# A change to a kernel

A Trainium2 kernel in Tile. Each change is traced through the code before it is run; then its result is given, and at the end why.

## The inputs

From the reference program:

~~~python
kernel_name = 'mk_conv_seq_d1_conv_nchw512_10f044'
def setup_inputs(seed: int = 0):
    np.random.seed(seed)
    _w = jnp.asarray
    def _rec_inputs():
        import jax
        import jax.numpy as jnp
        _gk = jax.random.key(seed)
        x = 7.22e-05 + 1 * jax.random.normal(jax.random.fold_in(_gk, 1), (16, 512, 32, 32), jnp.float32)
        return x
    x = _rec_inputs()
    def _L0_conv_setup():
        import jax, jax.numpy as jnp
        import numpy as np
        NUM_HEADS = 4
        NUM_GROUPS = 8
        EPS = 1e-05
        key = jax.random.key(seed)
        ks = jax.random.split(key, 4)
        b, c, h, w = (16, 512, 32, 32)
        x = jax.random.normal(ks[0], (b, c, h, w), dtype=jnp.float32)
        norm_gamma = jnp.ones((c,), dtype=jnp.float32)
        norm_beta = jnp.zeros((c,), dtype=jnp.float32)
        qkv_w = jax.random.normal(ks[1], (3 * c, c), dtype=jnp.float32) * c ** (-0.5)
        qkv_b = jnp.zeros((3 * c,), dtype=jnp.float32)
        proj_w = jax.random.normal(ks[2], (c, c), dtype=jnp.float32) * c ** (-0.5)
        proj_b = jnp.zeros((c,), dtype=jnp.float32)
        return {'x': x, 'norm_gamma': norm_gamma, 'norm_beta': norm_beta, 'qkv_w': qkv_w, 'qkv_b': qkv_b, 'proj_w': proj_w, 'proj_b': proj_b}
    _L0_conv_all = _L0_conv_setup()
    _L0_conv_in = {k: v for k, v in _L0_conv_all.items() if k in ('norm_gamma', 'norm_beta', 'qkv_w', 'qkv_b', 'proj_w', 'proj_b', )}
    del _L0_conv_all
    return {
        "x": x,
        "L0_conv_norm_gamma": _L0_conv_in["norm_gamma"],
        "L0_conv_norm_beta": _L0_conv_in["norm_beta"],
        "L0_conv_qkv_w": _L0_conv_in["qkv_w"],
        "L0_conv_qkv_b": _L0_conv_in["qkv_b"],
        "L0_conv_proj_w": _L0_conv_in["proj_w"],
        "L0_conv_proj_b": _L0_conv_in["proj_b"],
    }
~~~

## The kernel

This version passes the check below. Parts that the changes do not touch are left out, as marked.

~~~python
import heapq
import math
from contextlib import ExitStack, nullcontext
import concourse.bass as bass
import concourse.tile as tile
from concourse import mybir
from concourse.bass import ds, ts
from concourse.masks import make_identity
from concourse._compat import with_exitstack
F32 = mybir.dt.float32
F32R = mybir.dt.float32r
I32 = mybir.dt.int32
AF = mybir.ActivationFunctionType
ALU = mybir.AluOpType
AX = mybir.AxisListType
P = 128
HEADS = 4
GROUPS = 8
EPS = 1e-5
BLK = 32
HALF = 512
C12 = 4096.0
DOWN = 1.0 - 2.0**-13
UP = 1.0 + 1.0 / C12
SEED = -C12 / (C12 + 1.0)
LIMIT = 1e20
def plain(t):
    return t.bitcast(F32)
class Norm:
    def __init__(self, nc, gn, ps, avg, neghalf, gamma, beta, ncc, n, tags=("acc", "acc")):
        self.tags = tags
        self.nc, self.gn, self.ps, self.avg, self.neghalf = nc, gn, ps, avg, neghalf
        self.gamma, self.beta, self.ncc, self.n = gamma, beta, ncc, n
        self.pin = lambda ins: ins
    def chunk(self, mv, x, c):
        for step in self.chunk_steps(mv, x, c):
            step()
    def chunk_steps(self, mv, x, c):
        nc = self.nc
        st = self.gn.tile([P, self.n // HALF, 6], F32, tag="st", name="st")
        def half(h):
            return nc.vector.bn_stats(st[:, h, :], x[:, ts(h, HALF)])
        def whole():
            return nc.vector.bn_aggr(mv[:, c, :], st.rearrange("p h s -> p (h s)"))
        return [lambda h=h: half(h) for h in range(self.n // HALF)] + [whole]
    def group(self, mv, first=0):
        for step in self.group_steps(mv, first):
            step()
        return self.result
    def group_steps(self, mv, first=0, sign=1.0):
        nc, gn, k = self.nc, self.gn, mv.shape[1]
        t = {}
        def tile_(n):
            t[n] = gn.tile([P, k], F32, tag=n, name=n)
            return t[n]
        def bank(n):
            tag = self.tags[n == "pv"]
            t[n] = self.ps.tile([P, HALF], F32, tag=tag, name=n)[:, :k]
            return t[n]
        def scale():
            ins = nc.vector.tensor_mul(tile_("sc"), t["rstd"], self.gamma[:, first : first + k])
            self.result = t["mu"], t["sc"]
            return ins
        return [
            lambda: nc.tensor.matmul(bank("pm"), self.avg, mv[:, :, 0], start=True, stop=True),
            lambda: nc.vector.tensor_sub(tile_("d"), mv[:, :, 0], t["pm"]),
            lambda: nc.vector.tensor_mul(tile_("d2"), t["d"], t["d"]),
            lambda: nc.vector.tensor_add(tile_("vv"), t["d2"], mv[:, :, 1]),
            lambda: nc.vector.tensor_scalar_mul(tile_("mu"), t["pm"], sign),
            lambda: nc.tensor.matmul(bank("pv"), self.avg, t["vv"], start=True, stop=True),
            lambda: nc.vector.tensor_scalar_add(tile_("ve"), t["pv"], EPS),
            lambda: nc.gpsimd.tensor_tensor(
                tile_("rstd"), t["ve"], self.neghalf[:, :k], ALU.pow
            ),
            scale,
        ]
    def shift(self, mu, sc, first=0):
        nc, k = self.nc, mu.shape[1]
        t = self.gn.tile([P, k], F32, tag="t", name="t")
        self.pin(nc.vector.tensor_mul(t, mu, sc))
        sh = self.gn.tile([P, k], F32, tag="sh", name="sh")
        self.pin(nc.vector.tensor_sub(sh, self.beta[:, first : first + k], t))
        return sh
    def apply(self, xn, x, sc, sh, c, on_scalar):
        i = slice(c, c + 1)
        if on_scalar:
            return self.nc.scalar.activation(
                xn, x, AF.Identity, bias=sh[:, i], scale=sc[:, i]
            )
        return self.nc.vector.tensor_scalar(xn, x, sc[:, i], sh[:, i], ALU.mult, ALU.add)
# ... lines 91 to 103 left out
):
    nc = tc.nc
    B, C, N = x.shape
    NCC = C // P
    NH2 = N // HALF
    NB = N // P
    GC = C // GROUPS
    SCALE = 1.0 / math.sqrt(C // HEADS)
    assert C // HEADS == P and P % GC == 0 and GC % 32 == 0 and NCC == 4 and NH2 == 2
    dims = (B, C, N, NCC, NH2, NB, GC, SCALE)
    const = ctx.enter_context(tc.tile_pool(name="const", bufs=1))
    avg = const.tile([P, P], F32, name="avg")
    neghalf = const.tile([P, NCC], F32, name="neghalf")
    gamma_sb = const.tile([P, NCC], F32, name="gamma_sb")
    beta_sb = const.tile([P, NCC], F32, name="beta_sb")
    qkb_sb = const.tile([P, 2 * NCC], F32, name="qkb_sb")
    vb_sb = const.tile([P, NCC], F32, name="vb_sb")
    projb_sb = const.tile([P, NCC], F32, name="projb_sb")
    flag = const.tile([1, 1], I32, name="flag")
# ... lines 123 to 126 left out
    redo = nc.values_load(flag[0:1, 0:1], min_val=0, max_val=1,
                          skip_runtime_bounds_check_because="a comparison's result: 0 or 1")
    with tc.If(redo > 0, label="redo"):
        with ExitStack() as general:
            general_path(general, tc, x, sources, out, consts, dims)
class Job:
    def __init__(self, name, needs, first, second, finish, passes, whole=False):
        self.name, self.needs, self.whole = name, needs, whole
        self.first, self.second, self.finish = first, second, finish
        self.cost = 2 * (0.857 if whole else 3 * 0.227) * passes
WHOLE_COST, MAIN_COST, CROSS_COST = 2 * 0.857, 4 * 0.227, 2 * 0.227
PARTS = (0, 1)
FOLLOW = ((2, 3), (3, 4), (0, 5), (4, 6), (1, 7), (5, 8), (6, 9), (7, 10))
ORDER = ((1,), (6,), (7,), (5, 3), (4,), (2,))
FACTOR_A = {1: "a11", 2: "a12", 3: "s4", 4: "a22", 5: "s1", 6: "s2", 7: "s3"}
FACTOR_B = {1: "b11", 2: "b21", 3: "b22", 4: "t4", 5: "t1", 6: "t2", 7: "t3"}
SUMS_A = (("s1", "+", "a21", "a22"), ("s2", "-", "s1", "a11"), ("s3", "-", "a11", "a21"),
          ("s4", "-", "a12", "s2"))
SUMS_B = {"t1": ("b12", "b11"), "t2": ("b22", "t1"), "t3": ("b22", "b12"), "t4": ("t2", "b21")}
def fast_path(ctx, tc, x, sources, out, consts, flag, dims):
    nc = tc.nc
    B, C, N, NCC, NH2, NB, GC, SCALE = dims
    gamma, beta, qkv_wT, qk_b, v_b, proj_wT, proj_b = sources
    avg, neghalf, gamma_sb, beta_sb, qkb_sb, vb_sb, projb_sb = consts
    DRAM, PSUM = bass.MemoryType.DRAM, bass.MemoryType.PSUM
    KAPPA = SCALE * UP**3
    KC = NCC // 2
    PAIRS = NB // 2
    PRODUCTS = [p for some in ORDER for p in some]
    one = ctx.enter_context(tc.tile_pool(name="one", bufs=1))
    big = ctx.enter_context(tc.tile_pool(name="big", bufs=53))
    lpool = ctx.enter_context(tc.tile_pool(name="l", bufs=1))
    gn = ctx.enter_context(tc.tile_pool(name="gn", bufs=2))
    dpool = ctx.enter_context(tc.tile_pool(name="rows", bufs=4, space=DRAM))
    kept = ctx.enter_context(tc.tile_pool(name="kept", bufs=1, space=DRAM))
    ps = ctx.enter_context(tc.tile_pool(name="ps", bufs=3, space=PSUM))
    ps_o = ctx.enter_context(tc.tile_pool(name="ps_o", bufs=1, space=PSUM))
    latest = {}
    def pin(ins):
        latest[ins.ins.engine] = tc.keep_in_program_order(ins)
        return ins
    act, dve, pool, sp, pe = nc.scalar, nc.vector, nc.gpsimd, nc.sync, nc.tensor
    def title(*key):
        return "_".join(map(str, key))
    def whole_tile(name, dtype=F32):
        return big.tile([P, N], dtype, tag="big", name=name)
    def two_banks(name):
        return ps.tile([P, N], F32, tag="acc", name=name)
    done = set()
    def three(*key):
        return [whole_tile(title(*key, i), F32R) for i in range(3)]
    def part_steps(t, a, side, on_scalar, key):
        h, s, r = t
        hf, sf = plain(h), plain(s)
        def upper():
            if on_scalar:
                pin(act.mul(h, a(), DOWN))
            else:
                pin(dve.tensor_scalar_mul(h, a(), DOWN))
        def last():
            pin(dve.scalar_tensor_tensor(r, sf, -C12, hf, ALU.mult, ALU.add))
            done.add(key)
        if side == "x":
            return [upper, lambda: pin(dve.tensor_sub(s, a(), hf)), last]
# ... lines 191 to 194 left out
    def parts(key, a, side, on_scalar=False):
        t = three(*key)
        return t, part_steps(t, a, side, on_scalar, key)
    kept_w, wt, raw_w = {}, {}, {}
    for key in [("qk", p) for p in PRODUCTS] + [(k, i) for k in ("v", "proj") for i in range(2)]:
        for i in range(3):
            n = title("kept", *key, i)
            kept_w[key, i] = kept.tile([P, N], F32, tag=n, name=n)
    def new_w(b, key):
        wt[b, key] = three("w", b, *key)
    def load_w(b, key):
        t = wt[b, key] = [None] * 3
        for i in (1, 0, 2):
            t[i] = whole_tile(title("w", b, *key, i), F32R)
            pin(sp.dma_start(plain(t[i]), kept_w[key, i]))
        for k in range(2):
            done.add(("w", b, key, k))
    def load_raw(key, t):
        site, i = key
        raw_w[key] = t
        for k in range(2):
            m, u = 2 * i + k, t[:, ts(k, HALF)]
            if site == "v":
                pin(sp.dma_start(u, qkv_wT[ts(m, P), 2 * C : 3 * C]))
            else:
                pin(sp.dma_start(
                    u.rearrange("p (c n) -> p c n", c=NCC),
                    proj_wT.rearrange("(c p) n -> p c n", p=P)[:, :, ts(m, P)],
                ))
# ... lines 224 to 237 left out
    def factor_sums(g):
        def sum_(to, sign, i, j):
            f = dve.tensor_add if sign == "+" else dve.tensor_sub
            to, i, j = (raw_w[n][:, ts(g, HALF)] for n in (to, i, j))
            pin(f(to, i, j))
        return [lambda s=s: sum_(*s) for s in SUMS_A]
    def make_w(b, key, k, on_scalar=True):
        if (b, key) not in wt:
            new_w(b, key)
        w = [t[:, ts(k, HALF)] for t in wt[b, key]]
        source = raw_w[FACTOR_A[key[1]] if key[0] == "qk" else key][:, ts(k, HALF)]
        return part_steps(w, lambda: source, "w", on_scalar, ("w", b, key, k))
    def keep_w(b, key):
        for i in range(3):
            pin(pool.dma_start(kept_w[key, i], plain(wt[b, key][i])))
    raw_b, part_b, qkr, qp, kp, vs, vp, os_, op = {}, {}, {}, {}, {}, {}, {}, {}, {}
    def qk_job(b, p, g):
        key, name = ("qk", p), FACTOR_B[p]
        def a(k, c, w):
            return wt[b, key][k][:, ds(g * HALF + (w * KC + c) * P, P)]
        def moving(k, c):
            return part_b[b, name][k][:, ts(c, HALF)]
        def first():
            return [(w, a(1, c, w), moving(2, c)) for w in range(2) for c in range(KC)]
        def second():
            return [(w, a(k, c, w), moving(k // 2, c))
                    for w in range(2) for c in range(KC) for k in (0, 2)]
        def finish(banks):
            if p == PRODUCTS[0]:
                for w in range(2):
                    for h in (2 * g, 2 * g + 1):
                        qkr[b, w, h] = whole_tile(title("qk", b, w, h))
            for w in range(2):
                add(banks[:, ts(w, HALF)], w)
            done.add(("qk", b, p, g))
        def add(bank, w):
            c11, c12 = (qkr[b, w, 2 * g][:, ts(i, HALF)] for i in range(2))
            c21, c22 = (qkr[b, w, 2 * g + 1][:, ts(i, HALF)] for i in range(2))
            m = w * HEADS + 2 * g
            if p == 1:
                pin(act.activation(c11, bank, AF.Identity, bias=qkb2[:, m : m + 1]))
            elif p == 6:
                pin(dve.tensor_add(c12, bank, c11))
            elif p == 7:
                i = 2 * g + w
                pin(dve.scalar_tensor_tensor(
                    c21, bank, qkb_step[:, i : i + 1], c12, ALU.add, ALU.add
                ))
            elif p == 5:
                pin(dve.tensor_add(c22, bank, c21))
                pin(dve.tensor_add(c12, bank, c12))
            elif p == 3:
                pin(dve.tensor_add(c12, bank, c12))
            elif p == 4:
                pin(dve.tensor_sub(c21, c21, bank))
            else:
                pin(dve.tensor_add(c11, bank, c11))
        return Job(("qk", b, p, g), [("w", b, key, g), ("xp", b, name)], first, second, finish, KC)
    def whole_qk_job(b, w, h):
        m, g = w * HEADS + h, h // 2
        def weights(c):
            t = raw_w[f"a{h % 2 + 1}{c // KC + 1}"]
            return t[:, ds(g * HALF + (w * KC + c % KC) * P, P)]
        def second():
            return [(half, weights(c), x_of(b, c, half)) for half in range(NH2)
                    for c in range(NCC)]
        def finish(banks):
            qkr[b, w, h] = whole_tile(title("qk", b, w, h))
            pin(act.activation(qkr[b, w, h], banks, AF.Identity, bias=qkb2[:, m : m + 1],
                               scale=1.0 / UP))
            done.add(("qkw", b, w, h))
# ... lines 309 to 311 left out
    def load_again(b, m):
        again[b, m] = whole_tile(title("y", b, m))
        pin(pool.dma_start(again[b, m], x[b, ts(m, P), :]))
    def proj_job(b, m):
        key = ("proj", m // 2)
        def w(k, c):
            return wt[b + 1, key][k][:, ds(m % 2 * HALF + c * P, P)]
        def first():
            return [(i, w(1, c), op[b, c][2][:, ts(i, HALF)]) for i in range(2) for c in range(NCC)]
        def second():
            return [(i, w(k, c), op[b, c][k // 2][:, ts(i, HALF)])
                    for i in range(2) for c in range(NCC) for k in (0, 2)]
        def finish(banks):
            assert ("pb", m) in done
            t = again.pop((b, m))
            pin(dve.scalar_tensor_tensor(t, banks, pb2[:, m : m + 1], t, ALU.add, ALU.add))
            pin(pool.dma_start(out[b, ts(m, P), :], t))
        return Job(("proj", b, m), [("w", b + 1, key, m % 2)] + [("op", b, c) for c in range(NCC)],
                   first, second, finish, NCC)
    def v_job(b, pair):
        whole = b == 0
        def w(k, c):
            return wt[b, ("v", c // 2)][k][:, ts(c % 2, HALF)]
        half = pair // (PAIRS // 2)
        def block(c):
            return f"b{c // KC + 1}{half + 1}"
        def at_(c, i):
            return ds(c % KC * HALF + (2 * pair + i) % (NB // 2) * P, P)
        def first():
            return [(i, part_b[b, block(c)][2][:, at_(c, i)], w(1, c))
                    for i in range(2) for c in range(NCC)]
        def second():
            if whole:
                return [(i, raw_b[b, block(c)][:, at_(c, i)], raw_w["v", c // 2][:, ts(c % 2, HALF)])
                        for i in range(2) for c in range(NCC)]
            return [(i, part_b[b, block(c)][k // 2][:, at_(c, i)], w(k, c))
                    for i in range(2) for c in range(NCC) for k in (0, 2)]
        def finish(banks):
            vs[b, pair] = whole_tile(title("v", b, pair))
            scale = 1.0 if whole else UP
            pin(act.mul(vs[b, pair], banks, scale if 2 * pair in PARTS else scale / UP))
            done.add(("v", b, pair))
        needs = [("xn", b, c, half) for c in range(NCC)] if whole else [
            k for c in range(NCC) for k in (("w", b, ("v", c // 2), c % 2), ("xp", b, block(c)))]
        return Job(("v", b, pair), needs, first, second, finish, NCC, whole)
    def v_parts(b, pair):
        assert ("v", b, pair) in done
        vp[b, pair], steps = parts(("vp", b, pair), lambda: vs[b, pair], "w", True)
        return steps
    pt, pp, tot = {}, {}, {}
    def score_job(b, h, j):
        def finish(banks):
            pt[b, h, j] = whole_tile(title("p", b, h, j))
            pin(act.activation(pt[b, h, j], banks, AF.Exp, scale=KAPPA))
            done.add(("p", b, h, j))
        def first():
            return [(i, kp[b, h][1][:, ts(j, P)], qp[b, h][2][:, ts(i, HALF)]) for i in range(2)]
        def second():
            return [(i, kp[b, h][k][:, ts(j, P)], qp[b, h][k // 2][:, ts(i, HALF)])
                    for i in range(2) for k in (0, 2)]
        return Job(("att", b, h, j), [("qp", b, h), ("kp", b, h)], first, second, finish, 1)
    def p_parts(b, h, j):
        assert ("p", b, h, j) in done
        pp[b, h, j], steps = parts(("pp", b, h, j), lambda: pt[b, h, j], "x", True)
        return steps
    po, cross = {}, {}
    def v_of(b, h, j, k=None):
        t = vs[b, j // 2] if k is None else vp[b, j // 2][k]
        return t[:, ds(j % 2 * HALF + h * P, P)]
    def weighted_sum(b, h, j):
        head = [j for j, _ in FOLLOW]
        if j == head[0]:
            po[h] = ps_o.tile([P, N], F32, tag="o", name=title("po", b, h))
        if j in PARTS:
            assert ("pp", b, h, j) in done and ("vp", b, j // 2) in done, (b, h, j)
        for i in range(NH2):
            half = ts(i, HALF)
            if j in PARTS:
                for k in (0, 2):
                    pin(pe.matmul(po[h][:, half], v_of(b, h, j, k), pp[b, h, j][k // 2][:, half],
                                  start=False, stop=False, skip_group_check=True))
            else:
                pin(pe.matmul(po[h][:, half], v_of(b, h, j), pt[b, h, j][:, half],
                              start=(j == head[0]), stop=(j == head[-1]), skip_group_check=True))
            if j == head[-1]:
                if i == 0:
                    os_[b, h] = whole_tile(title("o", b, h))
                pin(act.copy(os_[b, h][:, half], po[h][:, half]))
        if j == head[-1]:
            t = cross[b, h] = two_banks(title("cross", b, h))
            for i in range(NH2):
                for n, j in enumerate(PARTS):
                    pin(pe.matmul(t[:, ts(i, HALF)], v_of(b, h, j, 1),
                                  pp[b, h, j][2][:, ts(i, HALF)], start=(n == 0),
                                  stop=(n == len(PARTS) - 1), skip_group_check=True))
            done.add(("po", b, h))
    def join(b, h):
        assert ("po", b, h) in done
        o = os_[b, h]
        pin(dve.scalar_tensor_tensor(o, cross.pop((b, h)), SEED, o, ALU.mult, ALU.add))
        done.add(("o_", b, h))
    def by_transfers(b, h):
        return b < B - 1 or h < HEADS - 2
    def running_sum(b, h, j):
        t = pt[b, h, j]
        assert all(("pp", b, h, i) in done for i in PARTS), (b, h, j)
        if by_transfers(b, h):
            pin(pool.dma_start(pt[b, h, j % 2], t, accum_op=ALU.add))
            return
        if j == 2:
            tot[b, h] = pt[b, h, 0]
            pin(dve.tensor_add(tot[b, h], pt[b, h, 0], pt[b, h, 1]))
        pin(dve.tensor_add(tot[b, h], tot[b, h], t))
        if j == NB - 1 and (b, h) != (B - 1, HEADS - 1):
            denominators(b, h)
    def sum_of_two(b, h):
        tot[b, h] = pt[b, h, 0]
        pin(dve.tensor_add(tot[b, h], pt[b, h, 0], pt[b, h, 1]))
        denominators(b, h)
    spans = one.tile([BLK, B * HEADS], F32, name="spans")
    rinv = {}
    def sums_over_keys(b, h):
        turned = whole_tile(f"tt_{b}_{h}")
        pin(dve.transpose(turned, tot.pop((b, h))))
        part = lpool.tile([P, N // BLK], F32, tag="part", name=f"part_{b}_{h}")
        pin(dve.tensor_reduce(part, turned.rearrange("p (c m) -> p c m", m=BLK), AX.X, ALU.add))
        l = lpool.tile([BLK, 4, BLK], F32, tag="l", name=f"l_{b}_{h}")
        pin(dve.tensor_add(l[:, 0, :], part[ts(0, BLK), :], part[ts(1, BLK), :]))
        pin(dve.tensor_add(l[:, 1, :], part[ts(2, BLK), :], part[ts(3, BLK), :]))
        pin(dve.tensor_add(l[:, 2, :], l[:, 0, :], l[:, 1, :]))
        return l
    def span(b, h, l, r):
        worst = lpool.tile([BLK, BLK], F32, tag="worst", name=f"worst_{b}_{h}")
        i = b * HEADS + h
        pin(dve.scalar_tensor_tensor(
            worst, l, 1.0, r, ALU.mult, ALU.max, accum_out=spans[:, i : i + 1]
        ))
    def denominators(b, h):
        l = sums_over_keys(b, h)
        pin(dve.transpose(l[:, 3, :], l[:, 2, :]))
        r = lpool.tile([BLK, BLK], F32, tag="r", bufs=2, name=f"r_{b}_{h}")
        pin(dve.reciprocal(r, l[:, 3, :]))
        row = dpool.tile([1, N], F32, tag="row", name=f"row_{b}_{h}")
        pin(pool.dma_start(row.rearrange("o (c i) -> (o c) i", i=BLK), r))
        span(b, h, l[:, 3, :], r)
        rinv[b, h] = whole_tile(f"rinv_{b}_{h}")
        pin(pool.dma_start(rinv[b, h], row.to_broadcast((P, N))))
    def divide(b, h):
        o = os_[b, h]
        assert ("o_", b, h) in done
        pin(dve.scalar_tensor_tensor(o, o, UP * UP, rinv.pop((b, h)), ALU.mult, ALU.mult))
        done.add(("o", b, h))
    norm = {}
    def x_of(b, c, half):
        return raw_b[b, f"b{c // KC + 1}{half + 1}"][:, ts(c % KC, HALF)]
    def load_x(b, c, half, eng=None):
        name = f"b{c // KC + 1}{half + 1}"
        if (b, name) not in raw_b:
            raw_b[b, name] = whole_tile(f"x_{b}_{name}")
        pin((eng or pool).dma_start(x_of(b, c, half), x[b, ts(c, P), ts(half, HALF)]))
    def chunk_steps(b, c):
        if c == 0:
            norm[b] = gn.tile([P, NCC, 2], F32, tag="mv", name=f"mv_{b}")
        mv = norm[b]
        st = gn.tile([P, NH2, 6], F32, tag="st", name=f"st_{b}_{c}")
        def half(i):
            pin(dve.bn_stats(st[:, i, :], x_of(b, c, i)))
        def both():
            pin(dve.bn_aggr(mv[:, c, :], st.rearrange("p h s -> p (h s)")))
        return [lambda i=i: half(i) for i in range(NH2)] + [both]
    def group_steps(b, k=None):
        k = k or slice(0, NCC)
        n = k.stop - k.start
        t = {}
        def small(name):
            t[name] = gn.tile([P, n], F32, tag=f"{name}{n}", name=f"{name}_{b}_{k.start}")
            return t[name]
        def bank(name, columns):
            if name == "pm":
                t["p"] = two_banks(title("group", b, k.start))
            i = 0 if name == "pm" else HALF
            t[name] = t["p"][:, i : i + n]
            pin(pe.matmul(t[name], avg, columns, start=True, stop=True))
        def about():
            mv = norm[b]
            pin(dve.tensor_sub(small("d"), mv[:, k, 0], t["pm"]))
            pin(dve.tensor_mul(small("d2"), t["d"], t["d"]))
            pin(dve.tensor_add(small("vv"), t["d2"], mv[:, k, 1]))
            pin(dve.tensor_copy(small("mu"), t["pm"]))
        def root():
            pin(dve.tensor_scalar_add(small("ve"), t["pv"], EPS))
            pin(pool.tensor_tensor(small("rstd"), t["ve"], neghalf[:, :n], ALU.pow))
        def scale():
            pin(dve.tensor_mul(small("sc"), t["rstd"], gamma_sb[:, k]))
            pin(dve.tensor_mul(small("t"), t["mu"], t["sc"]))
            pin(dve.tensor_sub(small("sh"), beta_sb[:, k], t["t"]))
            for c in range(n):
                norm[b, k.start + c] = t["sc"][:, c : c + 1], t["sh"][:, c : c + 1]
        return [
            lambda: bank("pm", norm[b][:, k, 0]), about, lambda: bank("pv", t["vv"]), root, scale,
        ]
    def normalise(b, c, half, on_scalar=False):
        sc, sh = norm[b, c]
        t = x_of(b, c, half)
        if on_scalar:
            pin(act.activation(t, t, AF.Identity, bias=sh, scale=sc))
        else:
            pin(dve.tensor_scalar(t, t, sc, sh, ALU.mult, ALU.add))
        done.add(("xn", b, c, half))
    def x_sum(b, name):
        i, j = (raw_b[b, k] for k in SUMS_B[name])
        raw_b[b, name] = whole_tile(f"x_{b}_{name}")
        pin(dve.tensor_sub(raw_b[b, name], i, j))
    def x_parts(b, name, on_scalar=False):
        if name[0] == "b":
            row, half = int(name[1]) - 1, int(name[2]) - 1
            assert all(("xn", b, KC * row + c, half) in done for c in range(KC))
        part_b[b, name], steps = parts(("xp", b, name), lambda: raw_b[b, name], "x", on_scalar)
        return steps
    def qk_parts(b, h, on_scalar=False):
        if b == 0 and h < 2:
            assert all(("qkw", b, w, h) in done for w in range(2)), (b, h)
        else:
            assert all(("qk", b, p, h // 2) in done for p in PRODUCTS), (b, h)
        qp[b, h], first = parts(("qp", b, h), lambda: qkr[b, 0, h], "x", on_scalar)
        kp[b, h], second = parts(("kp", b, h), lambda: qkr[b, 1, h], "w", on_scalar)
        return [s for two in zip(first, second) for s in two]
    def o_parts(b, h, on_scalar=False):
        assert ("o", b, h) in done
        op[b, h], steps = parts(("op", b, h), lambda: os_[b, h], "x", on_scalar)
        return steps
# ... lines 543 to 547 left out
        for some in ORDER:
# ... lines 549 to 571 left out
    begins, now, summed = [], 0.0, {}
    for job in jobs:
# ... lines 574 to 582 left out
    needed = {n: begins[max(0, i - 1)] for i, n in enumerate(names)}
    tasks, count = [], [0]
    def at(time, step):
        count[0] += 1
        heapq.heappush(tasks, (time, count[0], step))
    def spread(a, z, steps):
        for i, s in enumerate(steps):
            at(a + (z - a) * i / len(steps), s)
    def lazily(make_steps, n, *args):
        held = []
        def step(i):
            if i == 0:
                held.extend(make_steps(*args))
                assert len(held) == n, (len(held), n)
            held[i]()
        return [lambda i=i: step(i) for i in range(n)]
    def run_tasks(until):
        while tasks and tasks[0][0] <= until:
            heapq.heappop(tasks)[2]()
    def head(b, h):
        if h < HEADS:
            return start["att", b, h, 0]
        return start["v", b + 1, 0] if b + 1 < B else begins[-1]
    FETCH = 9.0
    for n in names:
        kind, b, *rest = n
        due = needed[n] - FETCH
        if kind == "v" and b and rest[0] == 0:
            for c in range(2):
                key = ("v", c)
                if b == 1:
                    at(due - 30 + 8 * c, lambda key=key: load_raw(key, whole_tile(title("raw", *key))))
                    for k in range(2):
                        u = due - 21 + 8 * c + 4 * k
                        spread(u, u + 3, lazily(make_w, 3, 1, key, k))
                    at(due - 12 + 8 * c, lambda key=key: keep_w(1, key))
                else:
                    at(due - 2 + c, lambda b=b, key=key: load_w(b, key))
        elif kind == "qk" and b and rest[1] == 0:
            at(due, lambda b=b, p=rest[0]: load_w(b, ("qk", p)))
        elif kind == "proj" and rest[0] % 2 == 0:
            key = ("proj", rest[0] // 2)
            if b == 0:
                at(due - 14, lambda key=key: load_raw(key, whole_tile(title("raw", *key))))
                for k in range(2):
                    at(due - 1, lambda m=rest[0] + k: projection_bias(m))
                    spread(due + 3 * k, due + 2 + 3 * k, lazily(make_w, 3, 1, key, k))
                at(due + 6, lambda key=key: keep_w(1, key))
            else:
                at(due, lambda b=b, key=key: load_w(b + 1, key))
    at(-60, lambda: [load_raw(("v", c), whole_tile(f"raw0_{c}")) for c in range(2)])
    at(-50, lambda: load_factors(0))
    at(0, lambda: load_factors(1))
    first_qk = start["qk", 0, PRODUCTS[0], 1]
    need_sum = {6: ("t1", "t2"), 7: ("t3",), 4: ("t4",)}
    steps, late = [], []
    for i, p in enumerate(PRODUCTS):
        to = steps if i < 5 else late
        to += [lambda n=n: x_sum(0, n) for n in need_sum.get(p, ())]
        to += lazily(x_parts, 3, 0, FACTOR_B[p], True)
        if i == 1:
            to += factor_sums(1)
        to += lazily(make_w, 3, 0, ("qk", p), 1)
    spread(11.0, 48.0, steps)
    spread(first_qk, first_qk + 8, late)
    steps = factor_sums(0)
    for p in PRODUCTS:
        steps += lazily(make_w, 3, 0, ("qk", p), 0)
        steps.append(lambda p=p: keep_w(0, ("qk", p)))
    spread(30.0, 48.0, steps[:16])
    spread(60.0, head(0, 0) + 4, steps[16:])
    last_x = {}
    def last_loads():
        t = raw_w["last"] = whole_tile("last_w")[:, :C]
        pin(sp.dma_start(t, proj_wT[ts(HEADS - 1, P), :]))
        for m in range(NCC):
            last_x[m] = whole_tile(f"last_x_{m}")
            pin(pool.dma_start(last_x[m], x[B - 1, ts(m, P), :]))
    for b in range(B):
        t = [head(b, h) for h in range(HEADS + 1)]
        if b + 1 < B:
            for c in range(NCC):
                for half in range(NH2):
                    at(t[0] + 6 + c, lambda c=c, b=b, half=half: load_x(b + 1, c, half))
                spread(t[0] + 15 + 3 * c, t[0] + 18 + 3 * c, lazily(chunk_steps, 3, b + 1, c))
            for i, s in enumerate(lazily(group_steps, 5, b + 1)):
                at(t[1] + 13 + 2.5 * i, s)
            spread(t[2] + 2, t[2] + 9, [lambda b=b, c=c, half=half: normalise(b + 1, c, half)
                                        for c in range(NCC) for half in range(NH2)])
            spread(t[2] + 10, t[3] + 20, [
                s for n in ("b11", "b21", "b12", "b22") for s in lazily(x_parts, 3, b + 1, n, True)
            ])
            a = t[4]
            steps = []
            for n in (("t1", "t2"), ("t3",)):
                steps += [lambda b=b, n=i: x_sum(b + 1, n) for i in n]
                steps += lazily(x_parts, 3, b + 1, n[-1], True)
            spread(a - 4, a + 15, steps + lazily(x_parts, 3, b + 1, "t1", True))
            z = start["qk", b + 1, 7, 0]
            spread(z, z + 6, [lambda b=b: x_sum(b + 1, "t4")] + lazily(x_parts, 3, b + 1, "t4", True))
        if b == 0:
            z = first_qk
            spread(z + 8, z + 18, lazily(qk_parts, 6, b, 0, True))
            spread(t[0] + 4, t[0] + 16, lazily(qk_parts, 6, b, 1, True))
        else:
            z = start["qk", b, PRODUCTS[-1], 1]
            spread(z + 0.5, z + 6.5, lazily(qk_parts, 6, b, 0, True))
            spread(z + 12, z + 26, lazily(qk_parts, 6, b, 1, True))
        for h in range(2, HEADS):
            spread(t[h - 2] + 10, t[h - 1] + 4, lazily(qk_parts, 6, b, h))
        spread(t[0] + 1, t[0] + 5, lazily(v_parts, 3, b, 0))
        for h in range(HEADS):
            for j in range(NB):
                u = start["att", b, h, j]
                if j in PARTS:
                    spread(u + 3.0, u + 7.5, lazily(p_parts, 3, b, h, j))
                else:
                    at(u + 5.0, lambda b=b, h=h, j=j: running_sum(b, h, j))
            if (b, h) == (B - 1, HEADS - 1):
                continue
            at(summed[b, h] + 2.0, lambda b=b, h=h: join(b, h))
            z = t[h + 1]
            if by_transfers(b, h):
                at(z + 10, lambda b=b, h=h: sum_of_two(b, h))
            at(z + (27 if by_transfers(b, h) else 14), lambda b=b, h=h: divide(b, h))
        if b == B - 1:
            a = t[HEADS - 1]
            for h in range(HEADS - 1):
                spread(a + 2 + 4 * h if h < 2 else a + 15, a + 5 + 4 * h if h < 2 else a + 19,
                       lazily(o_parts, 3, b, h, True))
            at(a - 30, last_loads)
            for m in range(2):
                at(a, lambda m=m: load_w(B, ("proj", m)))
        else:
            a = start["qk", b + 1, PRODUCTS[1], 1]
            z = start["proj", b, 0] - 6
            for h in range(HEADS):
                u = a + (z - a) * h / HEADS
                spread(u, u + (z - a) / HEADS, lazily(o_parts, 3, b, h, True))
            for m in range(NCC):
                at(start["proj", b, m] - 7, lambda b=b, m=m: load_again(b, m))
    pb2 = one.tile([P, NCC], F32, name="pb2")
    def projection_bias(m):
        a = two_banks(f"pb_{m}")[:, :1]
        for c in range(NCC):
            pin(pe.matmul(a, raw_w["proj", m // 2][:, ds(m % 2 * HALF + c * P, P)],
                          vb_sb[:, c : c + 1], start=(c == 0), stop=(c == NCC - 1)))
        pin(dve.tensor_add(pb2[:, m : m + 1], a, projb_sb[:, m : m + 1]))
        done.add(("pb", m))
    qkb2 = one.tile([P, 2 * NCC], F32, name="qkb2")
    qkb_step = one.tile([P, NCC], F32, name="qkb_step")
    def qk_biases():
        pin(dve.tensor_scalar_mul(qkb2, qkb_sb, 1.0 / UP))
        for pair in range(NCC):
            m = pair % 2 * HEADS + pair // 2 * 2
            pin(dve.tensor_sub(
                qkb_step[:, pair : pair + 1], qkb2[:, m + 1 : m + 2], qkb2[:, m : m + 1]
            ))
    at(3.0, qk_biases)
    primer = one.tile([BLK, 1], F32, name="primer")
    ones = one.tile([BLK, 1], F32, name="ones")
    pin(pool.memset(ones, 1.0))
    for c in range(NCC):
        for half in range(NH2):
            load_x(0, c, half, (sp, act)[half])
    for t, src in ((gamma_sb, gamma), (beta_sb, beta), (qkb_sb, qk_b), (vb_sb, v_b),
                   (projb_sb, proj_b)):
        pin(pool.dma_start(t, src))
    pin(act.activation(primer, ones, AF.Exp))
    pin(dve.memset(avg, 0.0))
    for g in range(P // GC):
        pin(dve.memset(avg[ts(g, GC), ts(g, GC)], 1.0 / GC))
    pin(dve.memset(neghalf, -0.5))
    run_tasks(-5.0)
    first_v = jobs[: PAIRS // 2]
    for job in first_v:
        job.banks = two_banks(f"first_{job.name[2]}")
    stats = [chunk_steps(0, c) for c in range(NCC)]
    groups = [group_steps(0, slice(c, c + 1)) for c in range(NCC)]
    def values(c, blocks):
        for j in blocks:
            job, i = first_v[j // 2], j % 2
            _, w, m = job.second()[i * NCC + c]
            pin(pe.matmul(job.banks[:, ts(i, HALF)], w, m, start=(c == 0), stop=(c == NCC - 1)))
    def warm(n):
        for _ in range(n):
            pin(pe.matmul(idle, avg, avg, start=True, stop=True))
    idle = ps_o.tile([P, N], F32, tag="o", name="idle")[:, :P]
    warm(14)
    for s in stats[0]:
        s()
    nothing = lambda: None
    for c in range(NCC):
        more = stats[c + 1] if c + 1 < NCC else [nothing] * 3
        steps = groups[c]
        if c < 2:
            fill = [lambda: warm(3 * c), lambda: warm(2 + 5 * c)]
        else:
            fill = [lambda j=j: values(c - 2, [j]) for j in range(2)]
        fill[0]()
# ... lines 783 to 791 left out
        for half in range(NH2):
# ... lines 793 to 796 left out
    values(NCC - 1, range(4))
    for job in first_v:
        job.finish(job.banks)
    def ready(job):
        missing = [k for k in job.needs if k not in done]
        assert not missing, (job.name, missing)
    def emit(job, products, begin, end):
        last = {i: n for n, (i, _, _) in enumerate(products)}
        seen = set()
        for n, (i, w, m) in enumerate(products):
            pin(pe.matmul(job.banks[:, ts(i, HALF)], w, m, start=begin and i not in seen,
                          stop=end and last[i] == n, skip_group_check=True))
            seen.add(i)
    def emit_first(job):
        job.banks = two_banks(title("acc", *job.name))
        if not job.whole:
            ready(job)
            emit(job, job.first(), True, True)
            pin(act.mul(job.banks, job.banks, SEED))
    def emit_second(job):
        ready(job)
        emit(job, job.second(), job.whole, True)
        job.finish(job.banks)
    emitted = len(first_v)
    run_tasks(begins[emitted])
    for n, job in enumerate(jobs):
# ... lines 823 to 831 left out
    b = B - 1
    h = HEADS - 1
    run_tasks(begins[-1] + 6)
    assert not tasks
    last_w = raw_w["last"]
    join(b, h)
    l = sums_over_keys(b, h)
    every = lpool.tile([P, BLK], F32, tag="part", name="every")
    pin(dve.reciprocal(every[:BLK], l[:, 2, :]))
    for q in range(1, P // BLK):
        pin(dve.tensor_copy(every[ts(q, BLK)], every[:BLK]))
    inv = whole_tile("rinv_last")
    for half in range(NH2):
        i, k = ts(half, HALF), HALF // BLK
# ... lines 846 to 848 left out
        pin(dve.scalar_tensor_tensor(
            os_[b, h][:, i], os_[b, h][:, i], UP, inv[:, i], ALU.mult, ALU.mult
        ))
    span(b, h, l[:, 2, :], every[:BLK])
    total = lpool.tile([BLK, BLK], F32, tag="total", name="total")
    row = lpool.tile([BLK, BLK], F32, tag="total_row", name="total_row")
    all_ = gn.tile([1, 1], F32, tag="fine", name="fine")
    pin(dve.memset(total, 0.0))
    pin(dve.tensor_reduce(total[:, :1], spans, AX.X, ALU.add))
    pin(dve.transpose(row, total))
    pin(dve.tensor_reduce(all_, row[:1], AX.X, ALU.add))
    pin(dve.tensor_scalar(flag, all_, LIMIT, 0.0, ALU.is_le, ALU.is_equal))
    banks = {}
    def last_w_of(m, k, c):
        return wt[B, ("proj", m // 2)][k][:, ds(m % 2 * HALF + c * P, P)]
    def last_first(m):
        if m < NCC - 1:
            a = banks[m] = two_banks(f"last_{m}")
        else:
            a = banks[m] = ps_o.tile([P, N], F32, tag="o", name=f"last_{m}")
        for half in range(NH2):
            for c in range(h):
                pin(pe.matmul(a[:, ts(half, HALF)], last_w_of(m, 1, c),
                              op[b, c][2][:, ts(half, HALF)], start=(c == 0), stop=(c == h - 1),
                              skip_group_check=True))
        pin(act.mul(a, a, SEED))
    def last_second(m):
        for half in range(NH2):
            for c in range(h):
                for k in (0, 2):
                    pin(pe.matmul(banks[m][:, ts(half, HALF)], last_w_of(m, k, c),
                                  op[b, c][k // 2][:, ts(half, HALF)], start=False, stop=False,
                                  skip_group_check=True))
# ... lines 882 to 886 left out
    for i, (m, half) in enumerate((m, half) for m in range(NCC) for half in range(NH2)):
        a, k = banks[m][:, ts(half, HALF)], ts(half, HALF)
        pin(pe.matmul(a, last_w[:, ts(m, P)], os_[b, h][:, k], start=False, stop=True,
                      skip_group_check=True))
        t = last_x[m][:, k]
        pin(dve.scalar_tensor_tensor(t, a, pb2[:, m : m + 1], t, ALU.add, ALU.add))
        pin((sp, act)[i % 2].dma_start(out[b, ts(m, P), k], t))
    for engine, ins in list(latest.items()):
        with tc.issue_after(ins.ins):
            tc.mark_branch_hint_location("redo", hint="LikelyTaken", engines=[engine])
def general_path(ctx, tc, x, sources, out, consts, dims):
    nc = tc.nc
    B, C, N, NCC, NH2, NB, GC, SCALE = dims
    qkv_wT, proj_wT = sources[2], sources[5]
    avg, neghalf, gamma_sb, beta_sb, qkb_sb, vb_sb, projb_sb = consts
    pool = ctx.enter_context(tc.tile_pool(name="g_one", bufs=1))
    work = ctx.enter_context(tc.tile_pool(name="g_two", bufs=2))
    rows = ctx.enter_context(tc.tile_pool(name="g_rows", bufs=NB))
    ps_s = ctx.enter_context(tc.tile_pool(name="g_ps_s", bufs=1, space=bass.MemoryType.PSUM))
    ps_t = ctx.enter_context(tc.tile_pool(name="g_ps_t", bufs=2, space=bass.MemoryType.PSUM))
    ps_a = ctx.enter_context(tc.tile_pool(name="g_ps_a", bufs=2, space=bass.MemoryType.PSUM))
    ident = pool.tile([P, P], F32, name="ident")
    make_identity(nc, ident)
    wqkv = [pool.tile([P, 3 * C], F32, name=f"gw_{c}") for c in range(NCC)]
    wproj = [pool.tile([P, C], F32, name=f"gwp_{c}") for c in range(NCC)]
# ... lines 912 to 915 left out
    def product(lhs, rhs):
        acc = ps_a.tile([P, HALF], F32, tag="acc", name="g_acc")
        for c in range(NCC):
            nc.tensor.matmul(acc, lhs(c), rhs(c), start=(c == 0), stop=(c == NCC - 1))
        return acc
    with tc.For_i(0, B, 1) as b:
        xs = [pool.tile([P, N], F32, name=f"gx_{c}") for c in range(NCC)]
        xn = [pool.tile([P, N], F32, name=f"gxn_{c}") for c in range(NCC)]
        vs = [pool.tile([P, C], F32, name=f"gv_{j}") for j in range(NB)]
        q = [pool.tile([P, N], F32, name=f"gq_{w}") for w in range(2)]
        o = [pool.tile([P, N], F32, name=f"go_{h}") for h in range(HEADS)]
        mv = work.tile([P, NCC, 2], F32, tag="mv", name="g_mv")
# ... lines 928 to 937 left out
        for h in range(HEADS):
# ... lines 939 to 947 left out
            l = work.tile([P, NB], F32, tag="l", name="g_l")
            ps = []
            for pair in range(NB // 2):
                s = ps_s.tile([P, 2, N], F32, tag="s", name="g_s")
# ... lines 952 to 957 left out
                nmax = work.tile([P, 2], F32, tag="nmax", name="g_nmax")
                nc.vector.tensor_reduce(nmax, s, AX.X, ALU.max, negate=True)
                nc.scalar.mul(nmax, nmax, SCALE)
                for i in range(2):
                    p = rows.tile([P, N], F32, tag="p", name="g_p")
# ... lines 963 to 967 left out
            rinv = work.tile([P, NB], F32, tag="rinv", name="g_rinv")
            nc.vector.reciprocal(rinv, l)
            for qb, p in enumerate(ps):
                nc.scalar.activation(p, p, AF.Identity, scale=rinv[:, qb : qb + 1])
                pT = work.tile([P, NB, P], F32, tag="pT", name="g_pT")
                for g in range(NB // 4):
                    t = ps_t.tile([P, 4, P], F32, tag="t", name="g_t")
# ... lines 975 to 977 left out
                acc = ps_a.tile([P, HALF], F32, tag="acc", name="g_po")
# ... lines 979 to 986 left out
        for i in range(NCC):
            for half in range(NH2):
                acc = product(lambda c: wproj[c][:, ts(i, P)], lambda c: o[c][:, ts(half, HALF)])
                y = work.tile([P, HALF], F32, tag="y", name="g_y")
# ... lines 991 to 995 left out
def kernel(**inputs):
# ... lines 997 to 999 left out
    def a(name):
        return np.asarray(inputs[name])
    def columns(v):
        return np.ascontiguousarray(v.reshape(-1, 128).T)
# ... lines 1004 to 1019 left out
    args = [
        nc.dram_tensor(f"in_{n}", v.shape, mybir.dt.from_np(v.dtype), kind="ExternalInput").ap()
        for n, v in arrays.items()
    ]
    args.append(nc.dram_tensor("out_y", (b, c, h * w), F32, kind="ExternalOutput").ap())
# ... lines 1025 to 1029 left out
~~~

## The check

Each version is built for the chip and then run in the instruction-level simulator with its race detector on. The run must end, and the outputs must be finite and agree with the reference within bounds. A version can fail by a data race, a semaphore race, a deadlock, NaN or inf, wrong values, a read of memory that it has not written, or a refusal by the build. The simulator fills memory that was never written with NaN and refuses most reads of bytes that still belong to an earlier tile. Tile gives a tile its slot at its first write; tiles of one tag take their slots in the order in which the code first writes them, while other ready work may be reordered; a deadlock over slots is found when the kernel is built.

## Change 1, to the kernel above

~~~diff
--- before.py
+++ after.py
@@ -159,8 +159,7 @@
     gn = ctx.enter_context(tc.tile_pool(name="gn", bufs=2))
     dpool = ctx.enter_context(tc.tile_pool(name="rows", bufs=4, space=DRAM))
     kept = ctx.enter_context(tc.tile_pool(name="kept", bufs=1, space=DRAM))
-    ps = ctx.enter_context(tc.tile_pool(name="ps", bufs=3, space=PSUM))
-    ps_o = ctx.enter_context(tc.tile_pool(name="ps_o", bufs=1, space=PSUM))
+    ps = ctx.enter_context(tc.tile_pool(name="ps", bufs=1, space=PSUM))
     latest = {}
     def pin(ins):
         latest[ins.ins.engine] = tc.keep_in_program_order(ins)
@@ -170,8 +169,14 @@
         return "_".join(map(str, key))
     def whole_tile(name, dtype=F32):
         return big.tile([P, N], dtype, tag="big", name=name)
-    def two_banks(name):
-        return ps.tile([P, N], F32, tag="acc", name=name)
+    turn, reserved = [0], set()
+    def two_banks(name, at=None):
+        if at is None:
+            at = turn[0] % 3
+            if at in reserved:
+                at = 0
+            turn[0] = at + 1
+        return ps.tile([P, N], F32, tag=f"pair{at}", name=name)
     done = set()
     def three(*key):
         return [whole_tile(title(*key, i), F32R) for i in range(3)]
@@ -381,7 +386,7 @@
     def weighted_sum(b, h, j):
         head = [j for j, _ in FOLLOW]
         if j == head[0]:
-            po[h] = ps_o.tile([P, N], F32, tag="o", name=title("po", b, h))
+            po[h] = two_banks(title("po", b, h), 3)
         if j in PARTS:
             assert ("pp", b, h, j) in done and ("vp", b, j // 2) in done, (b, h, j)
         for i in range(NH2):
@@ -393,12 +398,11 @@
             else:
                 pin(pe.matmul(po[h][:, half], v_of(b, h, j), pt[b, h, j][:, half],
                               start=(j == head[0]), stop=(j == head[-1]), skip_group_check=True))
-            if j == head[-1]:
-                if i == 0:
-                    os_[b, h] = whole_tile(title("o", b, h))
-                pin(act.copy(os_[b, h][:, half], po[h][:, half]))
         if j == head[-1]:
-            t = cross[b, h] = two_banks(title("cross", b, h))
+            os_[b, h] = whole_tile(title("o", b, h))
+            pin(act.copy(os_[b, h], po[h]))
+            t = cross[b, h] = two_banks(title("cross", b, h), 2)
+            reserved.add(2)
             for i in range(NH2):
                 for n, j in enumerate(PARTS):
                     pin(pe.matmul(t[:, ts(i, HALF)], v_of(b, h, j, 1),
@@ -409,12 +413,13 @@
         assert ("po", b, h) in done
         o = os_[b, h]
         pin(dve.scalar_tensor_tensor(o, cross.pop((b, h)), SEED, o, ALU.mult, ALU.add))
+        reserved.discard(2)
         done.add(("o_", b, h))
     def by_transfers(b, h):
-        return b < B - 1 or h < HEADS - 2
+        return b < B - 1 or h < 1
     def running_sum(b, h, j):
         t = pt[b, h, j]
-        assert all(("pp", b, h, i) in done for i in PARTS), (b, h, j)
+        assert j % 2 not in PARTS or ("pp", b, h, j % 2) in done, (b, h, j)
         if by_transfers(b, h):
             pin(pool.dma_start(pt[b, h, j % 2], t, accum_op=ALU.add))
             return
@@ -488,7 +493,7 @@
             return t[name]
         def bank(name, columns):
             if name == "pm":
-                t["p"] = two_banks(title("group", b, k.start))
+                t["p"] = two_banks(title("group", b, k.start), 2)
             i = 0 if name == "pm" else HALF
             t[name] = t["p"][:, i : i + n]
             pin(pe.matmul(t[name], avg, columns, start=True, stop=True))
@@ -695,16 +700,16 @@
             for j in range(NB):
                 u = start["att", b, h, j]
                 if j in PARTS:
-                    spread(u + 3.0, u + 7.5, lazily(p_parts, 3, b, h, j))
+                    spread(u + 3.0, u + 6.0, lazily(p_parts, 3, b, h, j))
                 else:
-                    at(u + 5.0, lambda b=b, h=h, j=j: running_sum(b, h, j))
+                    at(u + 3.4, lambda b=b, h=h, j=j: running_sum(b, h, j))
             if (b, h) == (B - 1, HEADS - 1):
                 continue
-            at(summed[b, h] + 2.0, lambda b=b, h=h: join(b, h))
+            at(summed[b, h] + 0.3, lambda b=b, h=h: join(b, h))
             z = t[h + 1]
             if by_transfers(b, h):
-                at(z + 10, lambda b=b, h=h: sum_of_two(b, h))
-            at(z + (27 if by_transfers(b, h) else 14), lambda b=b, h=h: divide(b, h))
+                at(z + 13, lambda b=b, h=h: sum_of_two(b, h))
+            at(z + (30 if by_transfers(b, h) else 14), lambda b=b, h=h: divide(b, h))
         if b == B - 1:
             a = t[HEADS - 1]
             for h in range(HEADS - 1):
@@ -723,7 +728,7 @@
                 at(start["proj", b, m] - 7, lambda b=b, m=m: load_again(b, m))
     pb2 = one.tile([P, NCC], F32, name="pb2")
     def projection_bias(m):
-        a = two_banks(f"pb_{m}")[:, :1]
+        a = two_banks(f"pb_{m}", 2)[:, :1]
         for c in range(NCC):
             pin(pe.matmul(a, raw_w["proj", m // 2][:, ds(m % 2 * HALF + c * P, P)],
                           vb_sb[:, c : c + 1], start=(c == 0), stop=(c == NCC - 1)))
@@ -756,7 +761,7 @@
     run_tasks(-5.0)
     first_v = jobs[: PAIRS // 2]
     for job in first_v:
-        job.banks = two_banks(f"first_{job.name[2]}")
+        job.banks = two_banks(f"first_{job.name[2]}", job.name[2])
     stats = [chunk_steps(0, c) for c in range(NCC)]
     groups = [group_steps(0, slice(c, c + 1)) for c in range(NCC)]
     def values(c, blocks):
@@ -767,7 +772,7 @@
     def warm(n):
         for _ in range(n):
             pin(pe.matmul(idle, avg, avg, start=True, stop=True))
-    idle = ps_o.tile([P, N], F32, tag="o", name="idle")[:, :P]
+    idle = two_banks("idle", 3)[:, :P]
     warm(14)
     for s in stats[0]:
         s()
@@ -862,10 +867,7 @@
     def last_w_of(m, k, c):
         return wt[B, ("proj", m // 2)][k][:, ds(m % 2 * HALF + c * P, P)]
     def last_first(m):
-        if m < NCC - 1:
-            a = banks[m] = two_banks(f"last_{m}")
-        else:
-            a = banks[m] = ps_o.tile([P, N], F32, tag="o", name=f"last_{m}")
+        a = banks[m] = two_banks(f"last_{m}", (0, 1, 3, 2)[m])
         for half in range(NH2):
             for c in range(h):
                 pin(pe.matmul(a[:, ts(half, HALF)], last_w_of(m, 1, c),
~~~

### Trace

1. Hunks in order.
- Pools: `ps` goes from bufs=3 to bufs=1, and `ps_o` is gone.
- `two_banks(name, at)`: tags `pair0`..`pair3`, each [P, N] F32 (4 KiB, two banks); state `turn`, `reserved`.
- `weighted_sum`: `po` moves to pair3; one `act.copy` over both halves after the loop; `cross` on pair2, then `reserved.add(2)`.
- `join`: `reserved.discard(2)`.
- `by_transfers`: last batch only h < 1, was h < 2.
- `running_sum`: weaker assert.
- `group_steps.bank`: pair2.
- Times: p_parts end u+6.0, running_sum u+3.4, join summed+0.3, sum_of_two z+13, divide z+30.
- `projection_bias`: pair2. First v jobs: explicit tags. `idle`: pair3. `last_first`: tags (0,1,3,2).

2. PSUM space. N = 1024, so a tile is 4096 bytes per partition. Four tags with bufs=1 make 16 KiB, the whole 8 banks. Formerly 3 × 4 + 4 = 16 KiB. Equal; `general_path` opens its pools after `fast_path`, as the `with ExitStack() as general` in the If shows. Space closes.

3. Start. `first_v = jobs[: PAIRS // 2]`, NB = 8, PAIRS = 4, so two jobs with name[2] = 0 and 1: pair0 and pair1. `idle` takes pair3. Groups, one per c, take pair2: four tiles in turn, each with pm at column 0 and pv at column 512. Each new one waits for the previous tile's readers (`root` reads `t["pv"]`), which are emitted before the next group's `bank("pm")` if the steps of c run before those of c+1. The left-out lines 783 to 796 drive them; formerly three slots were shared with two held by first_v, so one slot was left for groups too. Same slot count, so the order there was already one at a time.

4. After that, `turn[0]` is still 0. First `emit_first` takes pair0, whose first_v tile was read by `job.finish`, emitted earlier. Next 1, next 2, next 0. With turn = 3, `3 % 3 = 0`. With 2 reserved: at = 2 becomes 0, turn 1. So alternation 0,1,0,1. Question: can a tile be re-taken while its former owner still has accesses to be emitted in program order? That can deadlock, since engines are kept in program order by `pin`.

5. How many jobs are open at once? Lines 823 to 831 are left out; a likely lookahead emits the first of job n+1 before the second of job n. With three slots formerly, and `cross` or `group` also taking one, at most two jobs could be open plus one temporary tile. With jobs n and n+1 open, their tags must differ: consecutive calls with `at` None give 0,1,2,0,... or 0,1,0,1 when reserved. Transition cases: the reservation starts when turn is 2: the last job holds 1, the next takes 0. Good, differs. When turn is 3 (last job holds 2): the next takes 0. When turn is 1 (last 0): next takes 1. Consecutive always differ.

6. Now the explicit takers of pair2. `cross` takes pair2 at whatever point weighted_sum of the last j is called, possibly while an open job holds pair2. Then the PE cross matmuls wait for that job's finish reader. If that job's second matmuls come later on PE, this is a cycle: PE in-order waits on a slot freed only after PE instructions behind it. So the question is whether the job open when j = head[-1] = 7 is emitted may hold pair2.

7. FOLLOW: (7, 10), the product of j=7 is emitted after some later job (offset 10 from the head's first). The loop that calls weighted_sum is in 823 to 831. At the time of the call, open jobs would be those whose `emit_first` has run and `emit_second` has not. Formerly `cross` took the third rotating slot, so with one or two open it was safe. Now rotation at that point decides by the job count mod 3, with the restart effects of reservation.

8. Count by hand. Between two `cross` calls within a batch there are 8 score jobs per head (plus others between heads?). After `join` discards 2 the rotation resumes. Suppose the cross is made after job X's first. Reserved lasts until `join` at summed+0.3, meaning about one job. Let the last job open at cross hold tag s. Sequence for s = 1: during reservation next takes 0 (turn=2→2 reserved→0, turn 1); after it 1, 2, 0, 1, 2, 0, 1. Eight jobs starting at the 0: 0,1,2,0,1,2,0,1, so the eighth holds 1 again. Stable: with one redirected job, period 8 returns to 1. For s = 0: next takes 1 (not redirected), then 2,0,1,2,0,1,2: the eighth holds 2, if reservation has ended by then. For s = 2 a clash at once.

9. So the safety rests on the sequence being aligned. This count has been arranged with an eye on period 8: redirecting when turn is 2 yields the fixed point. Whether the jobs in between (7 qk products × 2, v pairs, proj) keep it is set by `jobs`, lines 543 to 582, left out. Whole jobs and projections interleave at batch edges; two crosses for heads 0..3 in each batch. The first arrival at s = 1 is not derivable from printed lines.

10. The other direction: an open job on pair2 when `projection_bias(m)` or `group_steps` comes. These are tasks run by `run_tasks` at times `due - 1` and t[1]+13+2.5*i. If a task runs between `emit_first` and `emit_second` of a job holding pair2, the bias matmul on PE waits for pair2's release, which needs that job's PE products behind it: a cycle. Does `run_tasks` run with a job open? The left-out loop decides. For the group: t["p"] is taken at step 0 (pm) and kept to `root` at +7.5, across several jobs (score job cost about 1.36 plus products). In that span rotation is not told: `reserved` is not added by `bank`. Rotating calls would give pair2 to a score job between pm and pv.

11. Follow it. Step pm at t[1]+13: tile G on pair2, matmul into G[:, 0:4]. Step about reads pm. About two jobs pass before step 2, `bank("pv")`, at +5.0: `t[name] = t["p"][:, HALF : HALF + n]`, matmul into the old tile G. Spacing 2.5 per step; a score job with its follower takes about 1.362 + 0.908 (plus cross): 2.27. From +0 to +7.5 about three jobs' firsts are emitted, so at least one takes pair2 with tag bufs=1 unless reserved. That job J's first write into pair2 needs G released; G's release depends on all its accessors, including root and pv's matmul, and the latter comes later on PE, held behind J by `pin(pe.matmul(...))`. J's matmul waits for `root`, root waits for pv matmul, which sits after J's on PE: a cycle.

12. Formerly: G took one rotating slot of three with bufs=3; the tag's slots are taken from whichever is free, so a pool allocates any freed slot: jobs could use the other two while G lived. So the passing code tolerated it; the new fixed tags do not, unless 2 is in `reserved` throughout. Is it? `reserved.add(2)` is in weighted_sum at cross of a head, discarded in `join` at summed+0.3. t[1] is the start of head 1; cross of head 0 comes around two to three jobs into head 1 (offset 10, i.e. job 2 of head 1, about 5 to 7 from t[1]). `summed[b, h]` is set in left-out lines, presumably the time of that sum, so join is near t[1]+7. Group starts at t[1]+13, in job 5 or 6 of head 1, ends at +20.5, past t[2] at about t[1]+18. The cross of head 1 comes at about t[2]+5. So the window 13 to 20.5 has no reservation.

13. Test the spacing: 8 score jobs × (1.362 + 0.908) + 0.908 = 19.1. Window between pm and pv is 5.0, that is 2.2 jobs; between pm and root 7.5, 3.3 jobs. Jobs in the fatal interval are those whose first is emitted between the pm and pv steps: 2 or 3, of three tags. Two jobs may take 0 and 1 and miss pair2, if the group's pm comes just when turn is 3 or 0. A job between pv and root is only fatal if its pair2 write stops root; root is DVE then, and PE waiting on it is fine unless DVE's order before root depends on J. J's finish is ACT, its seed mul is ACT; DVE root follows in its own order, after tasks that may wait for jobs already emitted before J or J itself only if emitted earlier than root. `emit_second` of J emitted before root, with a DVE reader such as p_parts' tensor_sub of J ahead of root, would cycle, but p_parts run at u+3.0.

14. Phase with step 8: with s = 1 at the cross, next jobs 0,1,2,0,1,2,0,1 for the firsts after the cross of job 10. Cross of head 0 lands when job about 2 or 3 of head 1 is open holding 1; then jobs 3: 0, 4: 1, 5: 2, 6: 0, 7: 1, next head 0: 2, 1: 0, 2: 1. pm at t[1]+13 falls around job 5 or 6 of head 1 (13/2.3 = 5.7). With the lookahead, first of 6 may be ahead or just being emitted: then pm comes after pair2's job 5 has its second done, the firsts of 6 (0) and 7 (1) fall in between, and pv at +5.0, near 18/2.3 = 7.8, before the next 2 at head 2 job 0. So the arrangement fits exactly the period: pair2 idle between job 5's finish and job 8's first. The chosen times make the fatal interval miss.

15. So step 11's cycle is not certain; the fixed point in 8 and the window in 14 align to deliberate numbers. The four biases run one at a time, each with its only reader `tensor_add` at once, needing just that no open job holds pair2.

16. Remaining. `po` and `idle`: pair3 sole owner until last m=2, which is emitted after the last head's products and copy. `last_first(3)` on pair2 follows `join(b, h)`, the cross reader; m order 0,1,2,3. Its placement (lines 823 to 886 partly) is unseen. The final read of the banks is per half, fine. The single ACT copy reads two banks, allowed; matmuls into both halves precede it. The has_written start on head[0]=2 per bank is unchanged.

17. `running_sum` at u+3.4: j=2 accumulates into pt[b,h,0], needing ("pp",b,h,0) emitted: u0+6.0 against u2+3.4, which is at least u0+6.1 with 1.362 for each of the two score jobs, holds; j=3 likewise for part 1. For non-transfers, j == 2 adds `pt[0]` and `pt[1]` into pt[0] in place: part 1 is read only; pt[1] is not written, so its parts stay correct. The assert covers only index 0, sufficient. `pt[b,h,j]` must exist at u+3.4: its score finish is emitted about u+2.3; p_parts at u+3.0 asks the same.

18. `by_transfers` false for h=1, B-1: denominators emitted at j == 7, divide at z+14, o_parts for h=1 at a+6 where a = t[3] and z = t[2], about 18 earlier: divided at t[2]+14 < t[3]+6. For h=0: divide t[1]+30 against t[3]+2 = t[1]+38ish. Holds. In earlier batches divide of head 3 is at t[4]+30, against o_parts later in the qk jobs; three more than before.

19. Weighing: values and races close, since Tile orders them. The risk is a slot cycle on pair2 through `bank("pm")`, `cross` or `projection_bias`, found at build; an assertion failing over times is second. The rotation with `reserved` lands on a consistent pattern, closed best by `if at in reserved: at = 0`. Forecast: passes, with deadlock the main alternative.

Verdict before the run: it passes the check (chance of passing: 66 in 100).

### Result

The version deadlocked.

~~~text
DeadlockException: Deadlock detected!
Tile acc_att_0_1_5_952 (needed by I-953, InstMatmult from kernel.py::812) is waiting for a slot of tag 'pair2' of pool 'ps' (bufs=1); all of that tag's slots are held by group_1_0_932.
If the tiles on a line above must be live at the same time, raise bufs= for their tag or give some of them another tag.
  line 1027, in kernel: with tile.TileContext(nc) as tc:
~~~

## Trying a fix

Step 11 found this cycle: `group_1_0_932` holds the one `pair2` slot, and `acc_att_0_1_5_952`, whose matmul I-953 comes from `emit`, is its job J. Step 14's alignment failed. Steps 6 and 10 show the same slip at `cross` and `projection_bias`; choosing an unowned pair mends all three.

~~~diff
--- before.py
+++ after.py
@@ -170,11 +170,11 @@
     def whole_tile(name, dtype=F32):
         return big.tile([P, N], dtype, tag="big", name=name)
-    turn, reserved = [0], set()
+    turn, owned = [0], {}
     def two_banks(name, at=None):
         if at is None:
-            at = turn[0] % 3
-            if at in reserved:
-                at = 0
+            order = [(turn[0] + i) % 3 for i in range(3)]
+            at = min(order, key=lambda i: i in owned.values())
             turn[0] = at + 1
+        owned[name] = at
         return ps.tile([P, N], F32, tag=f"pair{at}", name=name)
     done = set()
@@ -402,6 +402,5 @@
             os_[b, h] = whole_tile(title("o", b, h))
             pin(act.copy(os_[b, h], po[h]))
-            t = cross[b, h] = two_banks(title("cross", b, h), 2)
-            reserved.add(2)
+            t = cross[b, h] = two_banks(title("cross", b, h))
             for i in range(NH2):
                 for n, j in enumerate(PARTS):
@@ -414,5 +413,5 @@
         o = os_[b, h]
         pin(dve.scalar_tensor_tensor(o, cross.pop((b, h)), SEED, o, ALU.mult, ALU.add))
-        reserved.discard(2)
+        owned.pop(title("cross", b, h))
         done.add(("o_", b, h))
     def by_transfers(b, h):
@@ -494,5 +493,5 @@
         def bank(name, columns):
             if name == "pm":
-                t["p"] = two_banks(title("group", b, k.start), 2)
+                t["p"] = two_banks(title("group", b, k.start))
             i = 0 if name == "pm" else HALF
             t[name] = t["p"][:, i : i + n]
@@ -506,4 +505,5 @@
         def root():
             pin(dve.tensor_scalar_add(small("ve"), t["pv"], EPS))
+            owned.pop(title("group", b, k.start))
             pin(pool.tensor_tensor(small("rstd"), t["ve"], neghalf[:, :n], ALU.pow))
         def scale():
@@ -729,9 +729,10 @@
     pb2 = one.tile([P, NCC], F32, name="pb2")
     def projection_bias(m):
-        a = two_banks(f"pb_{m}", 2)[:, :1]
+        a = two_banks(f"pb_{m}")[:, :1]
         for c in range(NCC):
             pin(pe.matmul(a, raw_w["proj", m // 2][:, ds(m % 2 * HALF + c * P, P)],
                           vb_sb[:, c : c + 1], start=(c == 0), stop=(c == NCC - 1)))
         pin(dve.tensor_add(pb2[:, m : m + 1], a, projb_sb[:, m : m + 1]))
+        owned.pop(f"pb_{m}")
         done.add(("pb", m))
     qkb2 = one.tile([P, 2 * NCC], F32, name="qkb2")
@@ -803,4 +804,5 @@
     for job in first_v:
         job.finish(job.banks)
+        owned.pop(f"first_{job.name[2]}")
     def ready(job):
         missing = [k for k in job.needs if k not in done]
@@ -823,4 +825,5 @@
         emit(job, job.second(), job.whole, True)
         job.finish(job.banks)
+        owned.pop(title("acc", *job.name))
     emitted = len(first_v)
     run_tasks(begins[emitted])
~~~

While one of the three pairs is unowned, a new tile takes it, and every access to that pair's former tile already stands earlier in program order, so no cycle over pairs can form. Two open jobs and one temporary tile fit in three pairs; the unseen job loop likely opens no more, as the former three slots bore it. PSUM stays at 16 KiB. The later `divide` and `sum_of_two` may still hide a shortage in `big`. Chance of passing: 75 in 100.

The patched version passed the check.

The pass confirms that keeping owned pairs out of the rotation cures the deadlock; the shortage feared in `big` did not show. `cross` and `projection_bias` were not tested alone; steps 6 and 10 only raise the slip there as a question, so it is not shown. The patched version was not run on a chip. The patch gives up the fixed pair2 of the temporary tiles, puts `owned` in place of `reserved`, and keeps the rest. That two jobs at most are open stays a guess at left-out lines; with all pairs owned, `min` would still hand out an owned one.

## Why change 1 failed

The new owner of a one-slot tag waits for every use of the slot's last tile, so none of those uses may itself wait for the new owner's first write, be it through data, engine order or other instructions. Here, as step 11 has it, the group's `pv` matmul stands behind the job's first matmul on TensorE. The cycle here comes from `pin`, which keeps each engine in program order, together with bufs=1. Before the change, tag `acc` with bufs=3 let a job take whichever slot was free while the group tile lived.

On a chip. The build stops while the instructions are being ordered, so no program exists and nothing reaches a chip.

The trace in hindsight. Steps 11 and 12 had the cause. Step 14 went wrong by closing it: "The chosen times make the fatal interval miss." It assumed that the job open at `cross` holds `pair1`, which step 9 had called not derivable, and took rough times as exact.

Those times were also too short. Steps 11 and 13 charge every follower 0.908 (`MAIN_COST`), but `weighted_sum` splits only the products of `PARTS`; the other six j of a head run whole, which by `WHOLE_COST` is 1.714 each. By these printed costs a head takes about 23.9, not 19.1, and `t[1] + 13` falls before job 5 of head 1, not in job 5 or 6; the lines that compute `begins` are not shown. Step 12's `t[2]` at about `t[1]+18`, step 14's division by 2.3 and step 18's distances carry the same error; the orderings that step 18 concludes still hold.

Step 14's own sequence gives job 5 of head 1 `pair2`, and it set that job's first products before `pm`; the message has them waiting while the group tile already holds the slot.

The weighing in steps 15 and 19 should have rested on the printed contrast: `cross` reserves, the group does not. Step 15 also left `projection_bias` on a fixed pair2 resting on an unproved condition; the patched version drops that fixed tag too. Step 9 counts two crosses in each batch, but `weighted_sum` makes one per head, which is four.

To carry over. When a shared PSUM tag with several slots is split into fixed tags of one slot, check that no use of a tile has to wait, through data, engine order or other instructions, for the first write of the tile that takes its slot next. Where every engine keeps program order, keeping a tile out of the rotation until its last use is emitted is one sure way. Do not let estimated emission times stand in for that check.
